# Finer interleaving of the next group's sort with the edge-tile pipeline: split tally, place and sort units, and a new order of the vector engine's work in a trip

A Trainium2 kernel in raw Bass, reviewed for correctness before it was run.

## The reference

~~~python
import numpy as np
import jax
import jax.numpy as jnp
def _softmax(x, axis=-1):
    return jax.nn.softmax(x, axis=axis)
def _gelu(x):
    return jax.nn.gelu(x, approximate=True)
def _silu(x):
    return jax.nn.silu(x)
def _sigmoid(x):
    return jax.nn.sigmoid(x)
def _layernorm(x, axis=-1, eps=1e-05):
    m = jnp.mean(x, axis=axis, keepdims=True)
    v = jnp.var(x, axis=axis, keepdims=True)
    return (x - m) / jnp.sqrt(v + eps)
def _scatter_add(tgt, idx, src, axis=0):
    return tgt.at[idx].add(src)
def _segment_sum(src, seg, n):
    return jax.ops.segment_sum(src, seg, n)
kernel_name = 'mk_gnn_resnorm_d1_gnn_r8_579c97'
def setup_inputs(seed: int=0):
    np.random.seed(seed)
    _w = jnp.asarray
    def _rec_inputs():
        import jax
        import jax.numpy as jnp
        _gk = jax.random.key(seed)
        x = -0.0001006 + 1 * jax.random.normal(jax.random.fold_in(_gk, 1), (6250, 96), jnp.float32)
        _s = jax.random.randint(jax.random.fold_in(_gk, 2), (50000,), 0, 6250, jnp.int32)
        _d = jax.random.randint(jax.random.fold_in(_gk, 3), (50000,), 0, 6250, jnp.int32)
        _loop = jnp.arange(6250, dtype=jnp.int32)
        src = jnp.concatenate([_s, _d, _loop])
        dst = jnp.concatenate([_d, _s, _loop])
        _o = jnp.argsort(dst, stable=True)
        src = src[_o]
        dst = dst[_o]
        return (x, src, dst)
    x, src, dst = _rec_inputs()
    def _L0_gnn_setup():
        import jax, jax.numpy as jnp
        import numpy as np
        N_NODES = 6250
        N_EDGES = 100000
        D_MODEL = 96
        HEADS = 4
        key = jax.random.key(seed)
        ks = jax.random.split(key, 6)
        scale = 1.0 / np.sqrt(D_MODEL)
        return {'embeds': jax.random.normal(ks[0], (N_NODES, D_MODEL), dtype=jnp.float32), 'qW': jax.random.normal(ks[1], (D_MODEL, D_MODEL), dtype=jnp.float32) * scale, 'kW': jax.random.normal(ks[2], (D_MODEL, D_MODEL), dtype=jnp.float32) * scale, 'vW': jax.random.normal(ks[3], (D_MODEL, D_MODEL), dtype=jnp.float32) * scale, 'rows': jax.random.randint(ks[4], (N_EDGES,), 0, N_NODES, dtype=jnp.int32), 'cols': jax.random.randint(ks[5], (N_EDGES,), 0, N_NODES, dtype=jnp.int32)}
    _L0_gnn_all = _L0_gnn_setup()
    _L0_gnn_in = {k: v for k, v in _L0_gnn_all.items() if k in ('qW', 'kW', 'vW')}
    del _L0_gnn_all
    return {'x': x, 'src': src, 'dst': dst, 'L0_gnn_qW': _L0_gnn_in['qW'], 'L0_gnn_kW': _L0_gnn_in['kW'], 'L0_gnn_vW': _L0_gnn_in['vW']}
def reference(x, src, dst, L0_gnn_qW, L0_gnn_kW, L0_gnn_vW):
    import jax
    import jax.numpy as jnp
    def _L0_gnn_ref(embeds, qW, kW, vW, rows, cols):
        import jax, jax.numpy as jnp
        import numpy as np
        N_NODES = 6250
        N_EDGES = 100000
        D_MODEL = 96
        HEADS = 4
        nvar, d = embeds.shape
        dh = d // HEADS
        e = rows.shape[0]
        q = (embeds[rows] @ qW).reshape(e, HEADS, dh)
        k = (embeds[cols] @ kW).reshape(e, HEADS, dh)
        v = (embeds[cols] @ vW).reshape(e, HEADS, dh)
        scores = jnp.clip(jnp.einsum('ehd,ehd->eh', q, k), -10.0, 10.0)
        exp_s = jnp.exp(scores)
        norms = jax.ops.segment_sum(exp_s, rows, num_segments=nvar)[rows]
        w = exp_s / (norms + 1e-08)
        res = jax.ops.segment_sum(w[:, :, None] * v, rows, num_segments=nvar).reshape(nvar, d)
        return embeds + res
    x = _layernorm(x + _L0_gnn_ref(x, L0_gnn_qW, L0_gnn_kW, L0_gnn_vW, src, dst), axis=-1)
    return x
_drawn_inputs = setup_inputs
def setup_inputs(seed=0):
    import zlib
    import numpy as np
    out = dict(_drawn_inputs(seed))
    spreads = {}
    factors = {}
    for name, (base, spread) in spreads.items():
        noise = np.random.default_rng([zlib.crc32(name.encode()), seed]).standard_normal(out[name].shape)
        drawn = base * np.exp(spread * noise) if base else spread * noise
        out[name] = jnp.asarray(drawn.astype(out[name].dtype))
    for name, factor in factors.items():
        out[name] = (out[name] * factor).astype(out[name].dtype)
    return out
~~~

## The kernel before

This version passed the check below.

Parts that the change does not touch are left out, as marked.

~~~python
import concourse.bass as bass
from concourse import mybir
from contextlib import ExitStack
def gnn(nc, x, src, dst, qW, kW, vW, out):
    f32, i32, u16 = mybir.dt.float32, mybir.dt.int32, mybir.dt.uint16
    f16, bf16 = mybir.dt.float16, mybir.dt.bfloat16
    ALU = mybir.AluOpType
    ACT = mybir.ActivationFunctionType
    AX = mybir.AxisListType
    P = 128
    N, D = x.shape
    E = src.shape[0]
    HEADS = 4
    DH = D // HEADS
    NB = (N + P - 1) // P
    LASTB = N - (NB - 1) * P
    EP, EC = 125, E // 125
    assert EP * EC == E
    RW = D + HEADS
    U = 5
    R = 8
    SU = 10
    EARLY = 6
    KD = 3
    L = 6
    GC = [140, 200, 240, 270]
    G = len(GC)
    assert sum(GC) == EC and all(c % SU == 0 for c in GC)
    GT = [-(-((EP * c + NB * (P - 1)) // P) // U) * U for c in GC]
    PATTERN = [(1,) * R, (1, 1, 1, 0) * 2, (1, 1, 1, 0) * 2]
    SHARE = [(0, 1, 1, 1, 1, 1)] * (G - 1)
    C0 = [sum(GC[:g]) for g in range(G + 1)]
    V0 = [c // SU for c in C0]
    B0 = [sum(GT[:g]) // U for g in range(G + 1)]
    T0 = [b * U for b in B0]
    NT, NBT = T0[G], B0[G]
    CMAX, TMAX = max(GC), max(GT)
    assert TMAX + 1 <= 512 and P * TMAX < 1 << 16
    PC = 7
    NPC = NB // PC
    assert NPC * PC == NB
    LCH = [[(t, min(t + P, GT[g])) for t in range(0, GT[g], P)] for g in range(G)]
    PLAN = []
    def plan_iters(m, count):
        end = m + count
        looped = min(max(m, R), end)
        reps = max(0, min(end, NBT - L) - looped) // R
        PLAN.append(("iters", m, 0, [None] * (looped - m)))
        PLAN.append(("loop", looped, reps, 0, 0, (0,) * R))
        PLAN.append(("iters", looped + reps * R, 0, [None] * (end - looped - reps * R)))
        return end
    def plan_woven(m, g, pattern):
        v, end = V0[g], V0[g + 1]
        assert m >= R and sum(pattern) % 2 == 0
        PLAN.append(("iters", m, g, [v, v + 1]))
        m, v = m + 2, v + 2
        reps = (end - v) // sum(pattern)
        PLAN.append(("loop", m, reps, g, v, pattern))
        m, v = m + reps * R, v + reps * sum(pattern)
        units = []
        for k in range(2 * R):
            if v <= end:
                units.append(v if pattern[k % R] else None)
                v += pattern[k % R]
        PLAN.append(("iters", m, g, units))
        return m + len(units)
    def plan():
        RANK = ("mark", "count", "place0", "place1", "own")
        ranks = [["mark"], ["count"], [], ["place0", "place1", "own"]]
        v = V0[0]
        for i in range(NPC):
            if i < len(ranks):
                for name in ranks[i]:
                    PLAN.append(("piece", name, 0))
            PLAN.append(("piece", "project", i))
            if i >= len(ranks):
                PLAN.append(("sort", 0, v, v + EARLY // (NPC - len(ranks))))
                v += EARLY // (NPC - len(ranks))
        assert v == EARLY
        PLAN.append(("sort", 0, v, V0[1]))
        PLAN.append(("piece", "unpack", 0))
        m = plan_iters(-L, L)
        for g in range(G - 1):
            end = B0[g + 1] - L
            pattern = PATTERN[g]
            here = len(PLAN)
            woven = plan_woven(R, g + 1, pattern) - R
            del PLAN[here:]
            spare = end - m - woven - 1
# ... lines 90 to 102 left out
    kv_dram = nc.dram_tensor("kv_table", [NB * P, 2 * D], f32).ap()
    loc_dram = nc.dram_tensor("loc_rows", [NT, P], bf16).ap()
    with ExitStack() as ctx:
        def sb(name, shape, dt):
            return ctx.enter_context(nc.sbuf_tensor(name, shape, dt))
        def pb(name, shape, dt):
            return ctx.enter_context(nc.psum_tensor(name, shape, dt))
        def sem(name):
            return ctx.enter_context(nc.semaphore(name))
# ... lines 112 to 150 left out
        LW = P * SU
# ... lines 152 to 180 left out
        CH = PC * D
# ... lines 182 to 255 left out
        s_out = [sem("s_out0"), sem("s_out1")]
        s_past = sem("s_past")
        def wait(eng, s, v):
            if not (isinstance(v, int) and v <= 0):
                eng.wait_ge(s, v)
        def follow(eng, tiles, unit, pieces):
            for what in PLAN:
                if what[0] == "piece":
                    if what[1] in pieces:
                        pieces[what[1]](what[2])
                elif what[0] == "sort":
                    sort_stretch(eng, unit, *what[1:4])
                elif what[0] == "iters":
                    _, m0, g, units = what
                    for k, v in enumerate(units):
                        tiles(m0 + k, (m0 + k) % R)
                        if v is not None and unit:
                            v -= eng is nc.tensor
                            if V0[g] <= v < V0[g + 1]:
                                unit(g, v, v % 2)
                elif what[2]:
                    _, m0, reps, g, v0, pattern = what
                    v0 -= eng is nc.tensor
                    with eng.Fori(0, reps, 1) as i:
                        for k in range(R):
                            tiles(i * R + (m0 + k), (m0 + k) % R)
                            if pattern[k] and unit:
                                v = v0 + sum(pattern[:k])
                                unit(g, i * sum(pattern) + v, v % 2)
        def sort_stretch(eng, unit, g, v0, v1):
            if not unit:
                return
            a = min(v1, v0 + 2)
            b = a + max(0, v1 - 1 - a) // 2 * 2
            for v in range(v0, a):
                unit(g, v, v % 2)
            if b > a:
                with eng.Fori(a, b - 1, 2) as i:
                    for k in range(2):
                        unit(g, i + k, (a + k) % 2)
            for v in range(b, v1):
                unit(g, v, v % 2)
        def there(n):
            return not isinstance(n, int) or 0 <= n < NBT
        def blocks_of(engine, n):
            return nc.values_load_multi_w_load_instructions(
                blk_s[0:1, bass.ds(n * U, U)], engines=[engine], min_val=0, max_val=NB - 1,
                skip_runtime_bounds_check_because="clamped when the table is made")[1]
        block = ctx.enter_context(nc.Block())
        @block.sync
        def _(sp):
# ... lines 307 to 326 left out
            for g in range(G):
                for k, (a, b) in enumerate(LCH[g]):
                    if k == 0:
                        sp.wait_ge(s_loctc, g + 1)
                    sp.dma_start(loc_dram[T0[g] + a:T0[g] + b, :], loc_t[0:b - a, k, :]).then_inc(s_locw, 16)
                    written += 16
                sp.wait_ge(s_locw, written)
                def load_rows(n, nm):
                    wait(sp, s_oneT, n - R + 1)
                    sp.dma_start(loc_b[:, nm, :],
                                 loc_dram[bass.ds(n * U, U), :].rearrange("t e -> (t e)").partition_broadcast(P)
# ... lines 338 to 363 left out
            last = (NPC - 1) % 2
            sp.wait_ge(s_out[last], 16 * ((NPC + 1) // 2 + 1))
            sp.wait_ge(s_out[1 - last], 16 * (NPC // 2))
        @block.gpsimd
        def _(pool):
# ... lines 369 to 377 left out
                nc.gpsimd.tensor_tensor(qs, qs, q3[:, 0, bs, :], ALU.subtract).then_inc(s_r1, 1)
                pool.wait_ge(s_mid, i + 1)
                nc.gpsimd.tensor_tensor(q3[:, 2, bs, :], qs, q3[:, 1, bs, :], ALU.subtract).then_inc(s_lo, 1)
            pool.wait_ge(s_kvst[0], 16 * ((NPC + 1) // 2))
            pool.wait_ge(s_kvst[1], 16 * (NPC // 2))
            pool.wait_ge(s_lo, NPC)
            def tiles(m, mm):
                n, nm = m + L, (mm + L) % R
                if there(n):
                    pool.wait_ge(s_idx, n + 1)
                    pool.sem_inc(s_past, 1)
                    for u in range(U):
                        nc.gpsimd.indirect_dma_start(
                            kv[:, nm, u, :], None, kv_dram,
                            bass.IndirectOffsetOnAxis(ap=idx[:, nm, u:u + 1], axis=0)).then_inc(s_kv[nm], 16)
            follow(pool, tiles, None, {})
            for i in range(NPC + 2):
                if i < NPC:
# ... lines 396 to 408 left out
        def _(pe):
            def project(i):
                if True:
                    pe.wait_ge(s_x[i % 2], 16 * (i // 2 + 1))
                    if i == 0:
                        pe.wait_ge(s_const, 1)
                    if i == NPC - 1:
                        pe.wait_ge(s_xl, 16)
                    for h, (a, b) in enumerate(((0, 4), (4, PC))):
                        wait(pe, s_xtc, 2 * i + h - 1)
                        for j in range(a, b):
                            xb = xlast[:, :] if i * PC + j == NB - 1 else xc[:, i % 2, j, :]
                            last = nc.tensor.transpose(ps_q[h][0:D, (j - a) * P:(j - a + 1) * P], xb, ident_f[:, :])
                        last.then_inc(s_xt, 1)
                    for j in range(PC):
                        b = i * PC + j
                        if j == 0 or j == 4:
                            pe.wait_ge(s_xtc, 2 * i + 1 + (j == 4))
                        if j == 0 and i == 0:
                            pe.wait_ge(s_w, 48)
                        wait(pe, s_prjc, b - 3)
                        nc.tensor.matmul(ps_p[b % 4][:, 0:3 * D], xT[:, j, :], w_all[:, :],
                                         start=True, stop=True).then_inc(s_prj, 1)
            def mark(g):
                C = GC[g]
                steps = steps_m[:, 0:NB * (C + 2)].rearrange("p (b c) -> p b c", b=NB)
                pe.wait_ge(s_mark, g + 1)
                wait(pe, s_loctc, g)
                for c in range(0, C, SU):
                    last = nc.tensor.matmul(ps_a[0:EP, 0:NB * SU], ident_h[0:EP, 0:EP],
                                            steps[:, :, 2 + c:2 + c + SU], start=c == 0, stop=c == C - SU)
                last.then_inc(s_tally, 1)
            def count(g):
                pe.wait_ge(s_cnt, g + 1)
                nc.tensor.matmul(ps_a[:, 0:NB], tri_h[0:EP, :], cnt[:, :], start=True, stop=True)
                nc.tensor.matmul(ps_a[:, 64:64 + NB], ones_h[0:EP, :], cnt[:, :],
                                 start=True, stop=True).then_inc(s_pre, 1)
                pe.wait_ge(s_after, g + 1)
                nc.tensor.matmul(ps_a[:, 0:GT[g]], ones_h[:, :], after[:, 0:GT[g]],
                                 start=True, stop=True).then_inc(s_tab, 1)
            def unit(g, v, vm):
                w = GT[g] + 1
                first = isinstance(v, int) and v == V0[g]
                last = isinstance(v, int) and v == V0[g + 1] - 1
                if first:
                    pe.wait_ge(s_blk, g + 1)
                pe.wait_ge(s_lhs, v + 1)
                wait(pe, s_theta, v + 1 - EARLY)
                for j in range(SU):
                    for ps, lhs in ((ps_a, lhs_a), (ps_b, lhs_b)):
                        mm = nc.tensor.matmul(ps[:, 0:w], lhs[:, vm, :, j], theta[:, vm, j, 0:w],
                                              start=first and j == 0, stop=last and j == SU - 1)
                mm.then_inc(s_bin, 1)
            def unpack(g):
                pe.wait_ge(s_loc, g + 1)
                for k, (a, b) in enumerate(LCH[g]):
                    last = nc.tensor.transpose(ps_a[0:b - a, k * P // 2:(k + 1) * P // 2].bitcast(bf16),
                                               loc_s[:, a:b], ident_bf[:, :])
                last.then_inc(s_loct, 1)
            def tiles(m, mm):
                n, nm = m + 1, (mm + 1) % R
                if there(n):
                    blks = blocks_of(mybir.EngineType.PE, n)
                    pe.wait_ge(s_oneT, n + 1)
                    wait(pe, s_prod, n - 1)
                    for u in range(U):
                        for i in range(3):
                            last = nc.tensor.matmul(ps_q[nm % 2][:, u * D:(u + 1) * D],
                                                    onehT[:, nm % 4, u * P:(u + 1) * P],
                                                    q3[:, i, bass.ds(blks[u], 1), :].rearrange("p a d -> p (a d)"),
                                                    start=(i == 0), stop=(i == 2))
                    last.then_inc(s_q, 1)
                n, nm = m, mm
                if there(n):
                    wait(pe, s_one, n - 1)
                    for u in range(U):
                        last = nc.tensor.transpose(ps_t[nm % 2][:, u * P // 2:(u + 1) * P // 2].bitcast(bf16),
                                                   onehT[:, nm % 4, u * P:(u + 1) * P], ident_bf[:, :])
                    last.then_inc(s_ot, 1)
                n, nm = m - 1, (mm - 1) % R
                if there(n):
                    pe.wait_ge(s_one, n + 1)
                    pe.wait_ge(s_wv, n + 1)
                    wait(pe, s_acc, U * (n - 1))
                    for u in range(U):
                        last = nc.tensor.matmul(ps_r[nm % 2][:, u * RW:(u + 1) * RW], oneh[:, nm % 2, u, :],
                                                wv[:, nm % 2, u, :], start=True, stop=True)
                    last.then_inc(s_res, 1)
            follow(pe, tiles, unit, {"project": project, "mark": mark, "count": count, "unpack": unpack})
        @block.scalar
        def _(act):
            def project(i):
                if True:
                    for h, (a, b) in enumerate(((0, 4), (4, PC))):
                        act.wait_ge(s_xt, 2 * i + h + 1)
                        wait(act, s_prj, (i - 1) * PC + b)
                        nc.scalar.activation(xT[:, a:b, :].rearrange("p b n -> p (b n)"),
                                             ps_q[h][0:D, 0:(b - a) * P], ACT.Copy).then_inc(s_xtc, 1)
                    if i >= 2:
                        act.wait_ge(s_lo, i - 1)
                        act.wait_ge(s_kvst[i % 2], 16 * (i // 2))
                    for j in range(PC):
                        b = i * PC + j
                        act.wait_ge(s_prj, b + 1)
                        nc.scalar.activation(stg[:, i % 2, j, :], ps_p[b % 4][:, 0:3 * D],
                                             ACT.Copy).then_inc(s_prjc, 1)
                    bs = slice(i * PC, (i + 1) * PC)
                    act.wait_ge(s_prjc, PC * (i + 1))
                    nc.scalar.activation(q3[:, 0, bs, :], stg[:, i % 2, :, 0:D], ACT.Copy).then_inc(s_hi, 1)
                    if i:
                        split_mid(i - 1)
                if i == NPC - 1:
                    split_mid(i)
            def split_mid(i):
                act.wait_ge(s_r1, i + 1)
                nc.scalar.activation(q3[:, 1, i * PC:(i + 1) * PC, :], stg[:, i % 2, :, 0:D],
                                     ACT.Copy).then_inc(s_mid, 1)
            def unit(g, v, vm):
                if isinstance(v, int) and v < EARLY:
                    return
                if isinstance(v, int) and v == max(V0[g], EARLY):
                    act.wait_ge(s_pos, g + 1)
                wait(act, s_bin, v - 1)
                act.sem_inc(s_past, 1)
                w = GT[g] + 1
                for j in range(KD if g == 0 else 0, SU):
                    last = nc.scalar.activation(theta[:, vm, j, 0:w], iota_f[0:EP, 0:w], ACT.Sign,
                                                scale=-1.0,
                                                bias=pos_t[:, bass.ds(v * SU + j, 1)])
                last.then_inc(s_theta, 1)
            def unpack(g):
                w = GT[g] + 1
                act.wait_ge(s_bin, V0[g + 1])
                wait(act, s_sorted, g)
                nc.scalar.activation(cum_a[:, 0:w], ps_a[:, 0:w], ACT.Copy)
                nc.scalar.activation(cum_b[:, 0:w], ps_b[:, 0:w], ACT.Copy).then_inc(s_cum, 1)
                act.wait_ge(s_loct, g + 1)
                if g:
                    act.wait_ge(s_locw, 16 * sum(len(LCH[h]) for h in range(g)))
                for k, (a, b) in enumerate(LCH[g]):
                    last = nc.scalar.activation(loc_t[0:b - a, k, :],
                                                ps_a[0:b - a, k * P // 2:(k + 1) * P // 2].bitcast(bf16), ACT.Copy)
                last.then_inc(s_loctc, 1)
                act.wait_ge(s_sorted, g + 1)
            def tiles(m, mm):
                n, nm = m, mm
                if there(n):
                    wait(act, s_res, n - 1)
                    act.wait_ge(s_ot, n + 1)
                    nc.scalar.activation(oneh[:, nm % 2, :, :].rearrange("p u n -> p (u n)"),
                                         ps_t[nm % 2][:, 0:U * P // 2].bitcast(bf16), ACT.Copy).then_inc(s_one, 1)
                    act.wait_ge(s_clip, n + 1)
                    nc.scalar.activation(wv[:, nm % 2, :, D:RW],
                                         clipped[:, nm % 2, :].rearrange("p (u h) -> p u h", h=HEADS),
                                         ACT.Exp).then_inc(s_exp, 1)
                n, nm = m + L, (mm + L) % R
                if there(n):
                    stage(n, nm)
            def stage(n, nm):
                wait(act, s_wv, n - R + 1)
                act.sem_inc(s_past, 1)
                nc.scalar.activation(idx[:, nm, :], dst_s[:, bass.ds(n * U, U)], ACT.Copy).then_inc(s_idx, 1)
            follow(act, tiles, unit, {"project": project, "unpack": unpack})
            for i in range(NPC):
                act.wait_ge(s_cent, i + 1)
                nc.scalar.activation(sq[i % 2], cent[i % 2], ACT.Square).then_inc(s_sq, 1)
                act.wait_ge(s_var, i + 1)
                nc.scalar.activation(std[:, i % 2, :], var[:, i % 2, :], ACT.Sqrt).then_inc(s_std, 1)
        @block.vector
        def _(dve):
            own = [0]
            def link(ins):
                own[0] += 1
                ins.then_inc(s_own, 1)
                dve.wait_ge(s_own, own[0])
            dve.wait_ge(s_iota, 3)
            nc.vector.tensor_copy(iota_f[:, :], iota_i[:, :])
            nc.vector.tensor_copy(iota_h[:, :], iota_i[:, 0:GT[0] + 1])
            nc.vector.tensor_copy(iota_u[:, :], iota_i[:, 0:NB])
            link(nc.vector.tensor_copy(part_f[:, :], part_i[:, :]))
            nc.vector.tensor_scalar(part1_f[:, :], part_f[:, :], 1.0, None, ALU.add)
            nc.vector.tensor_scalar(ident_bf[:, :], iota_f[:, 0:P], part_f[:, 0:1], None, ALU.is_equal)
            nc.vector.tensor_scalar(ident_h[:, :], iota_f[:, 0:P], part_f[:, 0:1], None, ALU.is_equal)
            nc.vector.tensor_scalar(tri_h[:, :], iota_f[:, 0:P], part_f[:, 0:1], None, ALU.is_gt)
            nc.vector.tensor_scalar(ident_f[:, :], iota_f[:, 0:P], part_f[:, 0:1], None,
                                    ALU.is_equal).then_inc(s_const, 1)
            dve.wait_ge(s_const, 1)
            def group_views(g):
                C = GC[g]
                return (C, steps_m[:, 0:NB * (C + 2)].rearrange("p (b c) -> p b c", b=NB),
                        place_m[:, 0:NB * (C + 2)].rearrange("p (b c) -> p b c", b=NB))
            HALF = (NB + 1) // 2
            def mark(g):
                C, c0, c1 = GC[g], C0[g], C0[g + 1]
                s, d, t = src_i[:, c0:c1], dst_i[:, c0:c1], tmp_i[:, 0:C]
                _, steps, _ = group_views(g)
                if g == 0:
                    dve.wait_ge(s_src, 16)
                link(nc.vector.tensor_scalar(t, s, 7, None, ALU.logical_shift_right))
                link(nc.vector.tensor_copy(bin_u[:, 0:C], t))
                for b in range(NB):
                    last = nc.vector.tensor_scalar(steps[:, b, 2:C + 2], bin_u[:, 0:C], float(b), None, ALU.is_equal)
                last.then_inc(s_mark, 1)
                if g == 0:
                    dve.wait_ge(s_dst, 16)
                link(nc.vector.tensor_scalar(s, s, P - 1, 3, ALU.bitwise_and, ALU.logical_shift_left))
                link(nc.vector.tensor_scalar(t, d, 10, None, ALU.logical_shift_right))
                link(nc.vector.scalar_tensor_tensor(pay_a[:, c0:c1], s, 8.0, t, ALU.add, ALU.add))
                link(nc.vector.tensor_scalar(t, d, 1023, None, ALU.bitwise_and))
                link(nc.vector.tensor_copy(pay_b[:, c0:c1], t))
            def count(g):
                C, steps, _ = group_views(g)
                dve.wait_ge(s_tally, g + 1)
                link(nc.vector.tensor_reduce(cnt_f[:, :], ps_a[0:EP, 0:NB * SU].rearrange("p (b c) -> p b c", c=SU),
                                             axis=AX.X, op=ALU.add))
# ... lines 624 to 632 left out
                link(nc.vector.scalar_tensor_tensor(firstp[:, :], need[:, :], float(P), ps_a[:, 0:NB],
                                                    ALU.mult, ALU.add))
                nc.vector.tensor_scalar(after[:, 0:GT[g]], iota_f[:, 0:GT[g]], tend_p[:, 0:1], None,
                                        ALU.is_ge).then_inc(s_after, 1)
                link(nc.vector.tensor_tensor(endp[0:EP, :], firstp[0:EP, :], cnt_f[:, :], ALU.add))
                nc.vector.tensor_copy(step_i[:, 0:1], firstp[0:EP, 0:1])
                link(nc.vector.tensor_tensor(step_i[:, 1:NB], firstp[0:EP, 1:NB], endp[0:EP, 0:NB - 1],
                                             ALU.subtract))
                link(nc.vector.tensor_scalar(step_lo[:, :], step_i[:, :], 1023, None, ALU.bitwise_and))
                nc.vector.tensor_copy(steps[:, :, 1], step_lo[:, :])
                link(nc.vector.tensor_tensor(steps[:, :, 0], step_i[:, :], step_lo[:, :], ALU.subtract))
                dve.wait_ge(s_tab, g + 1)
                nc.vector.tensor_scalar(blk_s[0:1, T0[g]:T0[g + 1]], ps_a[0:1, 0:GT[g]], float(NB - P),
                                        float(NB - 1), ALU.add, ALU.min).then_inc(s_blk, 1)
            def place(g, b0, b1):
                C, steps, pl = group_views(g)
                a, b = b0 * (C + 2), b1 * (C + 2)
                link(nc.vector.tensor_tensor_scan(place_m[:, a:b], steps_m[:, a:b], steps_m[:, a:b],
                                                  0.0 if b0 == 0 else endp[0:EP, b0 - 1:b0], ALU.add, ALU.max))
                link(nc.vector.tensor_tensor(pl[:, b0:b1, 2:C + 2], pl[:, b0:b1, 2:C + 2],
                                             steps[:, b0:b1, 2:C + 2], ALU.mult))
            def place0(g):
                place(g, 0, HALF)
            def place1(g):
                place(g, HALF, NB)
            def own_position(g):
                C, _, pl = group_views(g)
                c0, c1 = C0[g], C0[g + 1]
                n = NB
                while n > 1:
                    h = n // 2
# ... lines 664 to 666 left out
                t, s = tmp_i[:, 0:C], src_i[:, c0:c1]
                link(nc.vector.tensor_scalar(t, pl[:, 0, 2:C + 2], -1.0, None, ALU.add))
                link(nc.vector.tensor_scalar(s, t, P - 1, None, ALU.bitwise_and))
                link(nc.vector.tensor_copy(pos_p[:, c0:c1], s))
                link(nc.vector.tensor_scalar(t, t, 7, None, ALU.logical_shift_right))
                nc.vector.tensor_scalar(pos_t[:, c0:c1], t, 0.5, None, ALU.add).then_inc(s_pos, 1)
                dve.wait_ge(s_pos, g + 1)
                if g == 0:
                    link(nc.vector.tensor_copy(iota_s[:, :, :],
                                               iota_f[:, 0:P].unsqueeze(2).to_broadcast([P, P, SU])))
            def unit(g, v, vm):
                wait(dve, s_bin, v - 1)
                cols = bass.ds(v * SU, SU)
                def spread(a):
                    return a[:, cols].unsqueeze(1).to_broadcast([EP, P, SU])
                if g == 0:
                    for j in range(SU if isinstance(v, int) and v < EARLY else KD):
                        nc.vector.tensor_scalar(theta[:, vm, j, 0:GT[g] + 1], iota_h[0:EP, 0:GT[g] + 1],
                                                pos_t[:, bass.ds(v * SU + j, 1)], 2.0, ALU.is_le, ALU.mult)
                wait(dve, s_lhs, v)
                nc.vector.tensor_tensor(lhs_1[:, :, :], iota_s[0:EP, :, :], spread(pos_p),
                                        ALU.is_equal).then_inc(s_one_lhs, 1)
                dve.wait_ge(s_one_lhs, v + 1)
                nc.vector.tensor_tensor(lhs_a[:, vm, :, :], lhs_1[:, :, :], spread(pay_a), ALU.mult)
                nc.vector.tensor_tensor(lhs_b[:, vm, :, :], lhs_1[:, :, :], spread(pay_b),
                                        ALU.mult).then_inc(s_lhs, 1)
            s_one_lhs = sem("s_one_lhs")
            def unpack(g):
                T, t0 = GT[g], T0[g]
                dve.wait_ge(s_cum, g + 1)
                link(nc.vector.tensor_tensor(dif_a[:, 0:T], cum_a[:, 0:T], cum_a[:, 1:T + 1], ALU.subtract))
                link(nc.vector.tensor_scalar(dif_b[:, 0:T], dif_a[:, 0:T], 4, None, ALU.logical_shift_right))
                link(nc.vector.tensor_copy(loc_s[:, 0:T], dif_b[:, 0:T]))
                link(nc.vector.tensor_scalar(dif_a[:, 0:T], dif_a[:, 0:T], 14, 9, ALU.bitwise_and,
# ... lines 701 to 703 left out
                dve.wait_ge(s_loc, g + 1)
                link(nc.vector.tensor_scalar(dif_b[:, 0:T], dif_b[:, 0:T], 1, None, ALU.logical_shift_right))
                nc.vector.tensor_tensor(dst_s[:, t0:t0 + T], dif_a[:, 0:T], dif_b[:, 0:T],
                                        ALU.bitwise_or).then_inc(s_sorted, 1)
                dve.wait_ge(s_sorted, g + 1)
                if g == 0:
                    dve.wait_ge(s_acc0, 1)
            def tiles(m, mm):
                def add_up(u):
                    n, nm = m - 2, (mm - 2) % R
                    if there(n):
                        wait(dve, s_acc, n * U + u)
                        at = acc[:, bass.ds(blks[u], 1), :].rearrange("p a d -> p (a d)")
                        nc.vector.tensor_tensor(at, at, ps_r[nm % 2][:, u * RW:(u + 1) * RW],
                                                ALU.add).then_inc(s_acc, 1)
                if there(m - 2):
                    blks = blocks_of(mybir.EngineType.DVE, m - 2)
                    dve.wait_ge(s_res, m - 2 + 1)
                add_up(0)
                n, nm = m, mm
                if there(n):
                    dve.wait_ge(s_kv[nm], (n - nm) * (16 * U // R) + 16 * U)
                    dve.wait_ge(s_q, n + 1)
                    nc.vector.tensor_tensor(prod[:, nm % 2, :].rearrange("p (u d) -> p u d", u=U),
                                            ps_q[nm % 2][:, 0:U * D].rearrange("p (u d) -> p u d", u=U),
                                            kv[:, nm, :, 0:D], ALU.mult).then_inc(s_prod, 1)
                add_up(1)
                n, nm = m - 1, (mm - 1) % R
                if there(n):
                    dve.wait_ge(s_exp, n + 1)
                    nc.vector.tensor_tensor(
                        wv[:, nm % 2, :, 0:D].rearrange("p u (h d) -> p u h d", h=HEADS),
                        kv[:, nm, :, D:2 * D].rearrange("p u (h d) -> p u h d", h=HEADS),
                        wv[:, nm % 2, :, D:RW].unsqueeze(3).to_broadcast([P, U, HEADS, DH]),
                        ALU.mult).then_inc(s_wv, 1)
                add_up(2)
                n, nm = m, mm
                if there(n):
                    dve.wait_ge(s_prod, n + 1)
                    nc.vector.tensor_reduce(score[:, nm % 2, :],
                                            prod[:, nm % 2, :].rearrange("p (h d) -> p h d", d=DH),
                                            axis=AX.X, op=ALU.add).then_inc(s_score, 1)
                add_up(3)
                n, nm = m + 2, (mm + 2) % R
                if there(n):
                    dve.wait_ge(s_locb[nm], (n - nm) * (16 // R) + 16)
                    wait(dve, s_q, n - 3)
                    wait(dve, s_ot, n - 3)
                    nc.vector.tensor_scalar(onehT[:, nm % 4, :], loc_b[:, nm, :], part1_f[:, 0:1], None,
                                            ALU.is_equal).then_inc(s_oneT, 1)
                n, nm = m, mm
                if there(n):
                    dve.wait_ge(s_score, n + 1)
                    nc.vector.tensor_scalar(clipped[:, nm % 2, :], score[:, nm % 2, :], -10.0, 10.0,
                                            ALU.max, ALU.min).then_inc(s_clip, 1)
                add_up(4)
            follow(dve, tiles, unit, {"mark": mark, "count": count, "place0": place0,
                                      "place1": place1, "own": own_position, "unpack": unpack})
            dve.wait_ge(s_acc, NT)
            link(nc.vector.tensor_scalar(den[:, :, :], acc[:, :, D:RW], 1e-8, None, ALU.add))
            nc.vector.reciprocal(den[:, :, :], den[:, :, :]).then_inc(s_den, 1)
            for i in range(NPC + 1):
                if i < NPC:
                    y = acc[:, i * PC:(i + 1) * PC, 0:D]
                    nx = PC if i < NPC - 1 else PC - 1
                    dve.wait_ge(s_xe[i % 2], 16 * (i // 2 + 1))
                    dve.wait_ge(s_div, i + 1)
                    last = nc.vector.scalar_tensor_tensor(y[:, 0:nx, :], xe[i % 2][:, 0:nx, :], 2.0, y[:, 0:nx, :],
                                                          ALU.mult, ALU.add)
                    if nx < PC:
                        last = nc.vector.scalar_tensor_tensor(y[:, nx, :], xlast[:, :], 2.0, y[:, nx, :],
                                                              ALU.mult, ALU.add)
                    link(last)
                    mu = mean[:, i % 2, :]
                    link(nc.vector.tensor_reduce(mu, y, axis=AX.X, op=ALU.add))
                    link(nc.vector.tensor_scalar(mu, mu, 1.0 / D, None, ALU.mult))
                    wait(dve, s_y, i - 1)
                    nc.vector.tensor_tensor(cent[i % 2], y, mu.unsqueeze(2).to_broadcast([P, PC, D]),
                                            ALU.subtract).then_inc(s_cent, 1)
# ... lines 783 to 790 left out
_INS = ['x', 'src', 'dst', 'L0_gnn_qW', 'L0_gnn_kW', 'L0_gnn_vW']
_OUTS = [((6250, 96), 'float32')]
def kernel(**inputs):
# ... lines 794 to 799 left out
    for name in _INS:
        a = _np.ascontiguousarray(inputs[name])
        arrays[f"in_{name}_dram"] = a
        args.append(nc.dram_tensor(f"in_{name}_dram", a.shape, _mybir.dt.from_np(a.dtype), kind="ExternalInput").ap())
    for i, (shape, dtype) in enumerate(_OUTS):
        dt = _mybir.dt.from_np(_np.dtype(dtype))
        args.append(nc.dram_tensor(f"out_{i}_dram", shape, dt, kind="ExternalOutput").ap())
# ... lines 807 to 811 left out
~~~

## The change

The change spreads the sorting of the next edge group more evenly among the tile trips of the current one. Tallying becomes three tensor-engine pieces, placing becomes three vector-engine pieces, and `SHARE` gives the trips between them. Within a trip, `tiles` now receives the sort unit: the scalar engine does half its `Sign` activations before `Exp` and half after staging, and the vector engine puts the last two accumulations between the unit's instructions. The vector engine also starts each trip with `prod` and `wv`, so the other engines are fed before the accumulation work.

~~~diff
--- before.py
+++ after.py
@@ -27,9 +27,9 @@
     G = len(GC)
     assert sum(GC) == EC and all(c % SU == 0 for c in GC)
     GT = [-(-((EP * c + NB * (P - 1)) // P) // U) * U for c in GC]
     PATTERN = [(1,) * R, (1, 1, 1, 0) * 2, (1, 1, 1, 0) * 2]
-    SHARE = [(0, 1, 1, 1, 1, 1)] * (G - 1)
+    SHARE = [(1, 2, 1, 1, 1, 2, 2, 2, 2, 2)] * (G - 1)
     C0 = [sum(GC[:g]) for g in range(G + 1)]
     V0 = [c // SU for c in C0]
     B0 = [sum(GT[:g]) // U for g in range(G + 1)]
     T0 = [b * U for b in B0]
@@ -64,10 +64,10 @@
                 v += pattern[k % R]
         PLAN.append(("iters", m, g, units))
         return m + len(units)
     def plan():
-        RANK = ("mark", "count", "place0", "place1", "own")
-        ranks = [["mark"], ["count"], [], ["place0", "place1", "own"]]
+        RANK = ("mark", "tally0", "tally1", "tally2", "count", "place0", "place1", "place2", "own")
+        ranks = [RANK[0:4], RANK[4:5], [], RANK[5:]]
         v = V0[0]
         for i in range(NPC):
             if i < len(ranks):
                 for name in ranks[i]:
@@ -267,22 +267,21 @@
                     sort_stretch(eng, unit, *what[1:4])
                 elif what[0] == "iters":
                     _, m0, g, units = what
                     for k, v in enumerate(units):
-                        tiles(m0 + k, (m0 + k) % R)
                         if v is not None and unit:
                             v -= eng is nc.tensor
-                            if V0[g] <= v < V0[g + 1]:
-                                unit(g, v, v % 2)
+                        sorts = v is not None and unit and V0[g] <= v < V0[g + 1]
+                        tiles(m0 + k, (m0 + k) % R, (g, v, v % 2) if sorts else None)
                 elif what[2]:
                     _, m0, reps, g, v0, pattern = what
                     v0 -= eng is nc.tensor
                     with eng.Fori(0, reps, 1) as i:
                         for k in range(R):
-                            tiles(i * R + (m0 + k), (m0 + k) % R)
-                            if pattern[k] and unit:
-                                v = v0 + sum(pattern[:k])
-                                unit(g, i * sum(pattern) + v, v % 2)
+                            v = v0 + sum(pattern[:k])
+                            sorts = pattern[k] and unit
+                            tiles(i * R + (m0 + k), (m0 + k) % R,
+                                  (g, i * sum(pattern) + v, v % 2) if sorts else None)
         def sort_stretch(eng, unit, g, v0, v1):
             if not unit:
                 return
             a = min(v1, v0 + 2)
@@ -380,9 +379,9 @@
                 nc.gpsimd.tensor_tensor(q3[:, 2, bs, :], qs, q3[:, 1, bs, :], ALU.subtract).then_inc(s_lo, 1)
             pool.wait_ge(s_kvst[0], 16 * ((NPC + 1) // 2))
             pool.wait_ge(s_kvst[1], 16 * (NPC // 2))
             pool.wait_ge(s_lo, NPC)
-            def tiles(m, mm):
+            def tiles(m, mm, sorts):
                 n, nm = m + L, (mm + L) % R
                 if there(n):
                     pool.wait_ge(s_idx, n + 1)
                     pool.sem_inc(s_past, 1)
@@ -428,17 +427,19 @@
                             pe.wait_ge(s_w, 48)
                         wait(pe, s_prjc, b - 3)
                         nc.tensor.matmul(ps_p[b % 4][:, 0:3 * D], xT[:, j, :], w_all[:, :],
                                          start=True, stop=True).then_inc(s_prj, 1)
-            def mark(g):
+            def tally(g, part):
                 C = GC[g]
                 steps = steps_m[:, 0:NB * (C + 2)].rearrange("p (b c) -> p b c", b=NB)
-                pe.wait_ge(s_mark, g + 1)
-                wait(pe, s_loctc, g)
-                for c in range(0, C, SU):
+                if part == 0:
+                    pe.wait_ge(s_mark, g + 1)
+                    wait(pe, s_loctc, g)
+                for c in range(C // SU * part // 3 * SU, C // SU * (part + 1) // 3 * SU, SU):
                     last = nc.tensor.matmul(ps_a[0:EP, 0:NB * SU], ident_h[0:EP, 0:EP],
                                             steps[:, :, 2 + c:2 + c + SU], start=c == 0, stop=c == C - SU)
-                last.then_inc(s_tally, 1)
+                if part == 2:
+                    last.then_inc(s_tally, 1)
             def count(g):
                 pe.wait_ge(s_cnt, g + 1)
                 nc.tensor.matmul(ps_a[:, 0:NB], tri_h[0:EP, :], cnt[:, :], start=True, stop=True)
                 nc.tensor.matmul(ps_a[:, 64:64 + NB], ones_h[0:EP, :], cnt[:, :],
@@ -464,9 +465,9 @@
                 for k, (a, b) in enumerate(LCH[g]):
                     last = nc.tensor.transpose(ps_a[0:b - a, k * P // 2:(k + 1) * P // 2].bitcast(bf16),
                                                loc_s[:, a:b], ident_bf[:, :])
                 last.then_inc(s_loct, 1)
-            def tiles(m, mm):
+            def tiles(m, mm, sorts):
                 n, nm = m + 1, (mm + 1) % R
                 if there(n):
                     blks = blocks_of(mybir.EngineType.PE, n)
                     pe.wait_ge(s_oneT, n + 1)
@@ -493,9 +494,12 @@
                     for u in range(U):
                         last = nc.tensor.matmul(ps_r[nm % 2][:, u * RW:(u + 1) * RW], oneh[:, nm % 2, u, :],
                                                 wv[:, nm % 2, u, :], start=True, stop=True)
                     last.then_inc(s_res, 1)
-            follow(pe, tiles, unit, {"project": project, "mark": mark, "count": count, "unpack": unpack})
+                if sorts:
+                    unit(*sorts)
+            follow(pe, tiles, unit, {"project": project, "tally0": lambda g: tally(g, 0), "tally1": lambda g: tally(g, 1),
+                                    "tally2": lambda g: tally(g, 2), "count": count, "unpack": unpack})
         @block.scalar
         def _(act):
             def project(i):
                 if True:
@@ -522,21 +526,23 @@
             def split_mid(i):
                 act.wait_ge(s_r1, i + 1)
                 nc.scalar.activation(q3[:, 1, i * PC:(i + 1) * PC, :], stg[:, i % 2, :, 0:D],
                                      ACT.Copy).then_inc(s_mid, 1)
-            def unit(g, v, vm):
+            def unit(g, v, vm, halves=(0, 1)):
                 if isinstance(v, int) and v < EARLY:
                     return
                 if isinstance(v, int) and v == max(V0[g], EARLY):
                     act.wait_ge(s_pos, g + 1)
-                wait(act, s_bin, v - 1)
-                act.sem_inc(s_past, 1)
+                if 0 in halves:
+                    wait(act, s_bin, v - 1)
+                    act.sem_inc(s_past, 1)
                 w = GT[g] + 1
                 for j in range(KD if g == 0 else 0, SU):
-                    last = nc.scalar.activation(theta[:, vm, j, 0:w], iota_f[0:EP, 0:w], ACT.Sign,
-                                                scale=-1.0,
-                                                bias=pos_t[:, bass.ds(v * SU + j, 1)])
-                last.then_inc(s_theta, 1)
+                    if j * 2 // SU in halves:
+                        last = nc.scalar.activation(theta[:, vm, j, 0:w], iota_f[0:EP, 0:w], ACT.Sign, scale=-1.0,
+                                                    bias=pos_t[:, bass.ds(v * SU + j, 1)])
+                if 1 in halves:
+                    last.then_inc(s_theta, 1)
             def unpack(g):
                 w = GT[g] + 1
                 act.wait_ge(s_bin, V0[g + 1])
                 wait(act, s_sorted, g)
@@ -549,22 +555,27 @@
                     last = nc.scalar.activation(loc_t[0:b - a, k, :],
                                                 ps_a[0:b - a, k * P // 2:(k + 1) * P // 2].bitcast(bf16), ACT.Copy)
                 last.then_inc(s_loctc, 1)
                 act.wait_ge(s_sorted, g + 1)
-            def tiles(m, mm):
+            def tiles(m, mm, sorts):
                 n, nm = m, mm
                 if there(n):
                     wait(act, s_res, n - 1)
                     act.wait_ge(s_ot, n + 1)
                     nc.scalar.activation(oneh[:, nm % 2, :, :].rearrange("p u n -> p (u n)"),
                                          ps_t[nm % 2][:, 0:U * P // 2].bitcast(bf16), ACT.Copy).then_inc(s_one, 1)
+                if sorts:
+                    unit(*sorts, halves=(0,))
+                if there(n):
                     act.wait_ge(s_clip, n + 1)
                     nc.scalar.activation(wv[:, nm % 2, :, D:RW],
                                          clipped[:, nm % 2, :].rearrange("p (u h) -> p u h", h=HEADS),
                                          ACT.Exp).then_inc(s_exp, 1)
                 n, nm = m + L, (mm + L) % R
                 if there(n):
                     stage(n, nm)
+                if sorts:
+                    unit(*sorts, halves=(1,))
             def stage(n, nm):
                 wait(act, s_wv, n - R + 1)
                 act.sem_inc(s_past, 1)
                 nc.scalar.activation(idx[:, nm, :], dst_s[:, bass.ds(n * U, U)], ACT.Copy).then_inc(s_idx, 1)
@@ -596,9 +607,8 @@
             def group_views(g):
                 C = GC[g]
                 return (C, steps_m[:, 0:NB * (C + 2)].rearrange("p (b c) -> p b c", b=NB),
                         place_m[:, 0:NB * (C + 2)].rearrange("p (b c) -> p b c", b=NB))
-            HALF = (NB + 1) // 2
             def mark(g):
                 C, c0, c1 = GC[g], C0[g], C0[g + 1]
                 s, d, t = src_i[:, c0:c1], dst_i[:, c0:c1], tmp_i[:, 0:C]
                 _, steps, _ = group_views(g)
@@ -650,12 +660,8 @@
                 link(nc.vector.tensor_tensor_scan(place_m[:, a:b], steps_m[:, a:b], steps_m[:, a:b],
                                                   0.0 if b0 == 0 else endp[0:EP, b0 - 1:b0], ALU.add, ALU.max))
                 link(nc.vector.tensor_tensor(pl[:, b0:b1, 2:C + 2], pl[:, b0:b1, 2:C + 2],
                                              steps[:, b0:b1, 2:C + 2], ALU.mult))
-            def place0(g):
-                place(g, 0, HALF)
-            def place1(g):
-                place(g, HALF, NB)
             def own_position(g):
                 C, _, pl = group_views(g)
                 c0, c1 = C0[g], C0[g + 1]
                 n = NB
@@ -673,9 +679,9 @@
                 dve.wait_ge(s_pos, g + 1)
                 if g == 0:
                     link(nc.vector.tensor_copy(iota_s[:, :, :],
                                                iota_f[:, 0:P].unsqueeze(2).to_broadcast([P, P, SU])))
-            def unit(g, v, vm):
+            def unit(g, v, vm, between=lambda i: None):
                 wait(dve, s_bin, v - 1)
                 cols = bass.ds(v * SU, SU)
                 def spread(a):
                     return a[:, cols].unsqueeze(1).to_broadcast([EP, P, SU])
@@ -685,10 +691,12 @@
                                                 pos_t[:, bass.ds(v * SU + j, 1)], 2.0, ALU.is_le, ALU.mult)
                 wait(dve, s_lhs, v)
                 nc.vector.tensor_tensor(lhs_1[:, :, :], iota_s[0:EP, :, :], spread(pos_p),
                                         ALU.is_equal).then_inc(s_one_lhs, 1)
+                between(0)
                 dve.wait_ge(s_one_lhs, v + 1)
                 nc.vector.tensor_tensor(lhs_a[:, vm, :, :], lhs_1[:, :, :], spread(pay_a), ALU.mult)
+                between(1)
                 nc.vector.tensor_tensor(lhs_b[:, vm, :, :], lhs_1[:, :, :], spread(pay_b),
                                         ALU.mult).then_inc(s_lhs, 1)
             s_one_lhs = sem("s_one_lhs")
             def unpack(g):
@@ -707,44 +715,42 @@
                                         ALU.bitwise_or).then_inc(s_sorted, 1)
                 dve.wait_ge(s_sorted, g + 1)
                 if g == 0:
                     dve.wait_ge(s_acc0, 1)
-            def tiles(m, mm):
+            def tiles(m, mm, sorts):
                 def add_up(u):
                     n, nm = m - 2, (mm - 2) % R
                     if there(n):
                         wait(dve, s_acc, n * U + u)
                         at = acc[:, bass.ds(blks[u], 1), :].rearrange("p a d -> p (a d)")
                         nc.vector.tensor_tensor(at, at, ps_r[nm % 2][:, u * RW:(u + 1) * RW],
                                                 ALU.add).then_inc(s_acc, 1)
-                if there(m - 2):
-                    blks = blocks_of(mybir.EngineType.DVE, m - 2)
-                    dve.wait_ge(s_res, m - 2 + 1)
-                add_up(0)
                 n, nm = m, mm
                 if there(n):
                     dve.wait_ge(s_kv[nm], (n - nm) * (16 * U // R) + 16 * U)
                     dve.wait_ge(s_q, n + 1)
                     nc.vector.tensor_tensor(prod[:, nm % 2, :].rearrange("p (u d) -> p u d", u=U),
                                             ps_q[nm % 2][:, 0:U * D].rearrange("p (u d) -> p u d", u=U),
                                             kv[:, nm, :, 0:D], ALU.mult).then_inc(s_prod, 1)
-                add_up(1)
                 n, nm = m - 1, (mm - 1) % R
                 if there(n):
                     dve.wait_ge(s_exp, n + 1)
                     nc.vector.tensor_tensor(
                         wv[:, nm % 2, :, 0:D].rearrange("p u (h d) -> p u h d", h=HEADS),
                         kv[:, nm, :, D:2 * D].rearrange("p u (h d) -> p u h d", h=HEADS),
                         wv[:, nm % 2, :, D:RW].unsqueeze(3).to_broadcast([P, U, HEADS, DH]),
                         ALU.mult).then_inc(s_wv, 1)
-                add_up(2)
+                if there(m - 2):
+                    blks = blocks_of(mybir.EngineType.DVE, m - 2)
+                    dve.wait_ge(s_res, m - 2 + 1)
+                add_up(0)
                 n, nm = m, mm
                 if there(n):
                     dve.wait_ge(s_prod, n + 1)
                     nc.vector.tensor_reduce(score[:, nm % 2, :],
                                             prod[:, nm % 2, :].rearrange("p (h d) -> p h d", d=DH),
                                             axis=AX.X, op=ALU.add).then_inc(s_score, 1)
-                add_up(3)
+                add_up(1)
                 n, nm = m + 2, (mm + 2) % R
                 if there(n):
                     dve.wait_ge(s_locb[nm], (n - nm) * (16 // R) + 16)
                     wait(dve, s_q, n - 3)
@@ -755,11 +761,17 @@
                 if there(n):
                     dve.wait_ge(s_score, n + 1)
                     nc.vector.tensor_scalar(clipped[:, nm % 2, :], score[:, nm % 2, :], -10.0, 10.0,
                                             ALU.max, ALU.min).then_inc(s_clip, 1)
-                add_up(4)
-            follow(dve, tiles, unit, {"mark": mark, "count": count, "place0": place0,
-                                      "place1": place1, "own": own_position, "unpack": unpack})
+                add_up(2)
+                if sorts:
+                    unit(*sorts, between=lambda i: add_up(3 + i))
+                else:
+                    add_up(3)
+                    add_up(4)
+            follow(dve, tiles, unit, {"mark": mark, "count": count, **{f"place{i}": lambda g, i=i: place(g, NB * i // 3, NB * (i + 1) // 3)
+                                                    for i in range(3)},
+                                      "own": own_position, "unpack": unpack})
             dve.wait_ge(s_acc, NT)
             link(nc.vector.tensor_scalar(den[:, :, :], acc[:, :, D:RW], 1e-8, None, ALU.add))
             nc.vector.reciprocal(den[:, :, :], den[:, :, :]).then_inc(s_den, 1)
             for i in range(NPC + 1):
~~~

## The check

The check is the build for the chip, then a run in the instruction-level simulator with its race detector on. The run must end, and the outputs must be finite and agree with the reference within bounds. The ways it can end:

A. it passes
B. a data race: two accesses to the same memory (SBUF, PSUM or DRAM) that nothing orders, a PSUM bank conflict among them
C. a semaphore race: a wait that different increments can meet, or an increment or clear that is not ordered with a wait and can change what the wait sees
D. deadlock or hang: instructions wait on each other for ever, whether the build finds the cycle, the simulator stops, or the run times out
E. NaN or inf turns up in an output or on the way
F. wrong values: finite, but they differ from the reference by more than the check allows
G. a read of memory that was never written or still holds another tile's data, or an access out of bounds
H. the build refuses the kernel: no space, an operand or instruction that the hardware rules do not allow, or a check of the builder such as low-precision accumulation
I. the chip stops the program with an error

## The review, before the run

Riskiest first: the vector engine's new order, since `wv` now runs before the trip's own `dve.wait_ge(s_res, m - 2 + 1)`.

**wv.** Trip m writes `wv[(m-1)%2]`, last read by the tensor engine's result m-3. Trip m-1 already waited for `s_res >= m-2`, which is that result, so the write stays ordered. `Exp` m writes the other columns after `s_res >= m-1`, as before.

**prod, score, clipped.**
- `prod` m reuses the buffer of m-2. Its reader `score` m-2 was observed by clip's wait on `s_score`.
- `clipped` m reuses what `Exp` m-2 read. The `s_exp >= m` wait of `wv` m-1 still precedes it.

**onehT, kv, idx.**
- `onehT` m+2 still waits for `s_q` and `s_ot >= m-1`.
- `kv` and `idx` reuse hangs on `s_wv >= n-R+1`, which follows both readers.

**Accumulation.** `blks` is loaded before `add_up(0)`, and each `add_up` waits `s_acc >= n*U+u`. Calls 3 and 4 run exactly once, either through `between` or in the else branch. `ps_r` is rewritten only after `s_acc >= U*(n-1)`.

**Sort buffers.**
- `lhs_1` is rewritten after `s_lhs >= v` and read after `s_one_lhs >= v+1`. The Trainium skill's "VectorE: DVE Perf Modes" says program order alone does not make a read-after-write safe, and that wait is kept.
- `theta` and `lhs_a/b` wait for `s_bin >= v-1`. The wait sits in half 0, and half 1 follows it on the same engine.
- `j*2//SU` gives 0 for j 0–4 and 1 for j 5–9, so every column is written once. `s_theta` rises once per unit that the scalar engine runs, from unit `EARLY` on.

**Deadlock.**
- DVE trip m needs q(m) and res(m-2) from PE trip m-1, and exp(m-1) from ACT trip m-1.
- PE trip m needs oneT(m+1) and prod(m-1) from DVE trip m-1, and wv(m-1) from step 2 of DVE trip m.
- ACT trip m needs ot(m) from PE trip m and clip(m) from DVE trip m.
- The moved waits on `s_bin >= v-1` need PE unit v-2. PE runs one unit behind, so that unit lies in an earlier trip.
- `Exp` behind half 0 and `add_up(3)` behind the unit's waits therefore close no cycle.
- DVE `count` waits for tally2, which needs only trips that DVE has already finished.

**Tally.** For 14, 20, 24 and 27 steps the bounds are 0/4/9/14, 0/6/13/20, 0/8/16/24 and 0/9/18/27, so they cover every step. `start` and `stop` each fall once, and `s_tally` rises once per group. The open group lives in `ps_a`, while trips write `ps_q`, `ps_t` and `ps_r`. Per the skill's "PSUM — Partial Sum Buffer", a first matmul clears only its own bank and quadrants. The units already kept `ps_a` open across trips. DVE changes `steps` columns 0 and 1 only after `s_tally`.

**Place.** The bounds are 0, 16, 32 and 49. The seed `endp[:, b0-1]` is the scan's state at the end of any block, because `step_i` is built from `firstp[b] - endp[b-1]`.

**Plan.** `GT` is 185, 245, 285, 315 and `B0` is 0, 37, 86, 143, 206. Spare trips come to 9, 16 and 20. Nine pieces take ten shares, just as five took six. In the first stretch `plan_woven` needs m >= 8. Nine spare trips suffice if the omitted code uses them all, and the old shares of 5 with per-share flooring would have reached only 5, so it must.

**Call sites.** The pool, PE, ACT and DVE `tiles` all take `sorts`. The sync engine loads rows in its own loop over groups. `sort_stretch` uses the defaults of `unit`. `HALF` has no visible user left.

**Numerics.** The sums and their order are unchanged.

**Least trust:** the omitted lines of `plan()` that consume `SHARE`, then registers, since `blks[3]` and `blks[4]` now live into the unit. Nothing shown suggests that either breaks.

A 86%, B 4%, C 1%, D 4%, E 0.5%, F 1.5%, G 0.5%, H 2%, I 0.5%.
Forecast: A

## The result

The version passed the check.

## Why

No run with a part left out is shown; the pass itself and the printed lines are the evidence.

**`wv` ahead of the trip's result wait.** In trip m the vector engine writes `wv[:, (m-1) % 2]`, last read by result m-3. Trip m-1 already executed `dve.wait_ge(s_res, m - 2 + 1)` with its own m, which is `s_res >= m-2`, so result m-3 was done. The scalar engine's `Exp` into columns `D:RW` keeps `wait(act, s_res, n - 1)`. With one buffer instead of two, the earlier trip's wait would not have covered the last reader.

**The last two adds behind the sort unit.** The tensor engine's result m-1 stands behind `wait(pe, s_acc, U * (n - 1))`, so it needs the adds of tile m-3. These are in vector trip m-1, where the last two now follow the unit's `wait(dve, s_bin, v - 1)`. That wait needs tensor unit v-2. The tensor engine runs one unit behind (`v -= eng is nc.tensor`), so unit v-2 lies in the trip where the vector engine had unit v-1, an earlier one. No cycle closes. `between` runs twice per unit and the else branch adds the same two, so `s_acc` gains U per tile. Losing one add would have left the vector engine's next `s_acc` wait unmet.

**Scalar halves.** `wait(act, s_bin, v - 1)` belongs to half 0, which comes first. Moved to half 1, it would no longer stand before the rewrite of columns 0 to 4 of `theta`, which unit v-2 reads. `j * 2 // SU` splits the ten columns 5 and 5; in group 0 the scalar engine starts at `KD`, which gives 2 and 5. `s_theta` still rises once per unit that the scalar engine runs, from unit `EARLY` on.

**`lhs_a` and `lhs_b`.** The read of `lhs_1` still follows `dve.wait_ge(s_one_lhs, v + 1)`. The only increment of `s_lhs` is on `lhs_b`, the last of the three instructions, so it covers `lhs_a` on the same in-order engine.

**Tally.** `start=c == 0` and `stop=c == C - SU` go by the group's column, not by the part. The ranges meet: 0/4/9/14 steps for 140 columns, and so on. A start per part would have dropped the earlier parts' sums, and an increment per part would have let `count` read an unfinished tally. The open sum survives the trips between parts because the printed trip code writes `ps_q`, `ps_t` and `ps_r`, and the units already held `ps_a` open over trips.

**Place.** The cuts at 16 and 32 are seeded with `endp[0:EP, b0 - 1:b0]`. `step_i[b]` is `firstp[b]` minus `endp[b-1]`, so any block boundary is a valid cut. In `lambda g, i=i:` the default binds i; without it all three pieces would have placed the last third.

**Plan.** Spare trips are 9, then 16 and 20 if each stretch starts where the one before ended, and `plan_woven` asserts `m >= R`, which is 8. The build passed, so that assert held.

**Not settled.** The lines that consume `SHARE` are left out, so where the pieces fall is not visible. The same goes for the bank of each PSUM tensor and the number of live registers. Whether the change saves time is not shown.

## On a chip

The Trainium skill's page "VectorE: DVE Perf Modes" records a trn2 bug in which dense completion increments from one engine can deadlock another, and this kernel increments semaphores from several engines in nearly every trip; whether the simulator models that is not shown. The gain from the new order rests on real timings of the five engines, and nothing shown measures them.

## The review in hindsight

The forecast was right. The deciding step was tracing `wv` to "Trip m-1 already waited for `s_res >= m-2`", which turns an apparently lost wait into one held a trip earlier. Placing tensor unit v-2 in an earlier trip then closed the question of deadlock.

There is a real gap. The deadlock list for tensor trip m names `oneT`, `prod` and `wv` but leaves out the waits on `s_one` and `wait(pe, s_acc, U * (n - 1))`. The latter depends on the very adds that were moved behind the unit's waits. The review mentions it only for the reuse of `ps_r`, and then asserts that `add_up(3)` behind those waits closes no cycle. The conclusion holds, because the adds needed are those of vector trip m-1, but the edge deserved its own line.

The plan check was a fair inference: it argued from the old shares that the omitted code uses the spare trips, and marked the place as the least trusted.

## What to carry to other kernels

When work moves ahead of a wait, look for the same wait in the previous trip and check with the buffer's depth that it covers the last reader. When work moves behind a wait, list every wait on other engines that depends on the moved work, and check that nothing the new wait needs stands behind one of them. When a piece is cut in parts, check that start, stop and the completion increment still go by the whole, and that closures made in a loop bind their index.
